# A change to a kernel

A Trainium2 kernel in raw Bass. Each change is traced through the code before it is run; then its result is given, and at the end why.

## The inputs

The reference program's inputs, by name, type and shape:

~~~text
x: float32 [32, 64, 288]
cond_1152: float32 [32, 288]
L0_cond_P: float32 [288, 64]
L0_cond_W: float32 [2016, 288]
L0_cond_b: float32 [2016]
L1_cond_W_qkv: float32 [288, 864]
L1_cond_b_qkv: float32 [864]
L1_cond_W_proj: float32 [288, 288]
L1_cond_b_proj: float32 [288]
L1_cond_W_fc1: float32 [288, 1152]
L1_cond_b_fc1: float32 [1152]
L1_cond_W_fc2: float32 [1152, 288]
L1_cond_b_fc2: float32 [288]
L1_cond_W_ada: float32 [288, 1728]
L1_cond_b_ada: float32 [1728]
~~~

## The kernel

This version passes the check below. Parts that the changes do not touch are left out, as marked.

~~~python
from contextlib import ExitStack
from math import factorial
import numpy as np
import concourse.bass as bass
from concourse import mybir
ALU = mybir.AluOpType
ACT = mybir.ActivationFunctionType
AX = mybir.AxisListType
F32 = mybir.dt.float32
B, L, C = 32, 64, 288
H, DH = 16, 18
D = 64
FF = 4 * C
KC, NK = 96, C // 96
NP = B // 2
G = 2
NG = NP // G
GT = G * 128
# ... lines 19 to 21 left out
SQUARINGS = 5
TERMS = 5
# ... lines 24 to 26 left out
C_ID = 0
C_ID2 = 128
C_M1 = C_ID2 + 64
C_M2 = C_M1 + 32
C_NGT = C_M2 + 32
C_LE = C_NGT + 64
C_LV = C_LE + 64
C_UP = C_LV + 6 * 64
# ... lines 35 to 42 stand in the diff
    c[i, C_ID + i] = 1
    c[i, C_ID2 + i % 64] = 1
    r, q = np.arange(32)[:, None], np.arange(32)[None, :]
    for p in range(4):
        top = p % 2 == 0
        c[32 * p:32 * p + 32, C_M1:C_M1 + 32] = (q > r) if top else -1.0 * (q < r)
        c[32 * p:32 * p + 32, C_M2:C_M2 + 32] = -1.0 * (q < r) if top else (q > r)
    i, j = np.arange(64)[:, None], np.arange(64)[None, :]
    c[:64, C_NGT:C_NGT + 64] = -1.0 * (i > j)
    c[:64, C_LE:C_LE + 64] = i <= j
    for level in range(6):
        s = 1 << level
        c[:64, C_LV + 64 * level:C_LV + 64 * level + 64] = ((i // s) % 2 == 0) & (j // s == i // s + 1)
    c[:64, C_UP:C_UP + 64] = j > i
# ... lines 57 to 63 stand in the diff
    with ExitStack() as ctx:
        def sb(name, shape):
            return ctx.enter_context(nc.sbuf_tensor(name, shape, F32))
        def sem(name):
            return ctx.enter_context(nc.semaphore(name))
        ps = ctx.enter_context(nc.psum_tensor("ps", [128, 8, 512], F32))
        cst = sb("cst", [128, NCONST])
# ... lines 71 to 75 left out
        wf1 = sb("wf1", [KC, NK, FF])
        wf2 = sb("wf2", [128, NF, C])
        bqs, bks = sb("bqs", [128, 4]), sb("bks", [128, 4])
        bvs, bps, bf2s = sb("bvs", [128, C]), sb("bps", [128, C]), sb("bf2s", [128, C])
        bf1s = sb("bf1s", [128, NF])
# ... lines 81 to 87 stand in the diff
        eT = sb("eT", [KC, NK, B])
        areaA = sb("areaA", [128, NK * NP * 128 + 768])
        xTs = areaA[0:KC, 0:NK * 2048].rearrange("p (k t) -> p k t", k=NK)
        hx = areaA[:, 0:NF * GT].rearrange("p (n t) -> p n t", n=NF)
        hg = areaA[:, NF * GT:2 * NF * GT].rearrange("p (n t) -> p n t", n=NF)
        hs = areaA[:, 2 * NF * GT:3 * NF * GT].rearrange("p (n t) -> p n t", n=NF)
        areaB = sb("areaB", [128, NK * 6 * C])
        wada = areaB[0:KC, :].rearrange("p (k n) -> p k n", k=NK)
        Pm = areaB[:, 0:2048].rearrange("p (r q m) -> p r q m", r=4, q=4)
        Pt = areaB[:, 2048:4096].rearrange("p (r q m) -> p r q m", r=4, q=4)
# ... lines 98 to 104 stand in the diff
        areaD = sb("areaD", [128, 2048])
        Fm = areaD[:, 0:1024].rearrange("p (n j) -> p n j", n=NP)
        Am = areaD[:, 1024:2048].rearrange("p (n j) -> p n j", n=NP)
        Vb = areaD[:, 0:G * 8 * 4 * VW].rearrange("p (g n b v) -> p g n b v", g=G, n=8, b=2)
        oN = areaD[:, 1216 + 0:1216 + G * 2 * 8 * DH].rearrange("p (g b n d) -> p g b n d", g=G, b=2, n=8)
        areaE = sb("areaE", [128, 2048])
        zT = areaE[:, 0:1024].rearrange("p (n t) -> p n t", n=NP)
        wT = areaE[:, 1024:2048].rearrange("p (n t) -> p n t", n=NP)
# ... lines 113 to 131 stand in the diff
        Z, Zt = sb("Z", [D, D]), sb("Zt", [D, D])
        Ztl = sb("Ztl", [D, 6, D])
        X, Xt = sb("X", [D, D]), sb("Xt", [D, D])
        P1, P2 = sb("P1", [D, D]), sb("P2", [D, D])
        tV = sb("tV", [D, D])
        Fq = sb("Fq", [D, 2, D])
        Us = sb("Us", [KC, NK, D])
        Ut = sb("Ut", [128, C])
        hT = sb("hT", [KC, NK, GT])
        xn = sb("xn", [128, G, C])
        st = sb("st", [128, G, 6])
        mv = sb("mv", [128, G, 2])
        ve = sb("ve", [128, G])
        held = sb("held", [1, 1])
# ... lines 146 to 152 stand in the diff
        ld_w, ld_m, ld_f = sem("ld_w"), sem("ld_m"), sem("ld_f")
        s_silu, s_exp = sem("s_silu"), sem("s_exp")
# ... lines 155 to 164 stand in the diff
        a_Q, a_q, a_K, a_k, a_V, a_v = (sem(n) for n in ("a_Q", "a_q", "a_K", "a_k", "a_V", "a_v"))
        a_S, a_mx, a_sub, a_exp, a_PT, a_pt = (sem(n) for n in ("a_S", "a_mx", "a_sub", "a_exp", "a_PT", "a_pt"))
        a_PV, a_rd, a_o, a_OT, a_ot, a_Y, a_y, a_res = (sem(n) for n in (
            "a_PV", "a_rd", "a_o", "a_OT", "a_ot", "a_Y", "a_y", "a_res"))
        s_vz = sem("s_vz")
        m_st, m_rs, m_xn, m_T, m_mod, m_hT = (sem(n) for n in ("m_st", "m_rs", "m_xn", "m_T", "m_mod", "m_hT"))
        m_F, m_sq, m_hx, m_in, m_th, m_g = (sem(n) for n in ("m_F", "m_sq", "m_hx", "m_in", "m_th", "m_g"))
        m_Y, m_y, m_res, m_out = (sem(n) for n in ("m_Y", "m_y", "m_res", "m_out"))
        out_t = out.rearrange("(n t) c -> t n c", t=128)
# ... lines 174 to 182 stand in the diff
            sp.dma_start(wada, Wada).then_inc(ld_ada, 16)
            sp.dma_start(bac[:], bada_col).then_inc(ld_ada, 16)
# ... lines 185 to 191 stand in the diff
            for b in range(2):
                for half in range(2):
                    at = 64 * b + 32 * half
                    sp.dma_start(Fm[at:at + 32], rows[b]).then_inc(ld_f, 16)
            with sp.Fori(0, NG) as u:
                sp.wait_ge(m_res, 2 * u + 2)
                sp.dma_start(out_t[:, bass.ds(G * u, G)], xs[:, bass.ds(G * u, G)]).then_inc(m_out, 16)
            sp.wait_ge(m_out, 16 * NG)
        @block.gpsimd
        def _(pool):
            for t, src in ((wq, Wq), (wk, Wk), (wv, Wv), (wp, Wp), (bqs, bq), (bks, bk), (bvs, bv), (bps, bp)):
# ... lines 203 to 213 stand in the diff
            def shift(mod, done, n, which, g):
                pool.wait_ge(mod, n)
                pool.tensor_tensor(hT[:].rearrange("p k (b t) -> p k b t", b=4),
                                   hT[:].rearrange("p k (b t) -> p k b t", b=4),
                                   adaT[:, which, :, bass.ds(4 * g, 4)].unsqueeze(3).broadcast_to([KC, NK, 4, L]),
                                   ALU.add).then_inc(done, 1)
            def residual(yready, done, n, g, gate):
                pool.wait_ge(yready, n)
                pool.tensor_tensor(tp[:], tp[:], gate[:, bass.ds(G * g, G)], ALU.mult).then_inc(done, 1)
                pool.wait_ge(done, 2 * n - 1)
                pool.tensor_tensor(xs[:, bass.ds(G * g, G)], xs[:, bass.ds(G * g, G)], tp[:], ALU.add).then_inc(done, 1)
# ... lines 225 to 250 left out
            with pool.Fori(1, NG - 1) as u:
                mstep(u, True, True)
            mstep(NG - 1, True, False)
            residual(m_y, m_res, NG, NG - 1, gate_m)
        @block.scalar
# ... lines 256 to 267 stand in the diff
                    nc.scalar.activation(kT[:, c], ps[:, 6 + c // 2, 256 * (c % 2):256 * (c % 2) + 256],
                                         ACT.Identity, bias=bks[:, c:c + 1]).then_inc(a_k, 1)
            def ot_out(n):
                act.wait_ge(a_OT, n)
                for g in range(G):
                    for q in range(2):
                        src = ps[0:72, 6 + g, :].rearrange("p (b q h t) -> p q h b t", b=2, q=2, h=2)[:, q]
                        nc.scalar.activation(oT[:, g, q].rearrange("p h (b t) -> p h b t", b=2), src,
                                             ACT.Copy).then_inc(a_ot, 1)
# ... lines 277 to 280 left out
            def pt_out(n):
                for r in range(4):
                    act.wait_ge(a_PT, 4 * n - 3 + r)
                    nc.scalar.activation(Pt[:, r].rearrange("p q m -> p (q m)"), ps[:, r, :], ACT.Copy).then_inc(a_pt, 1)
# ... lines 285 to 299 left out
            def mstep(u):
# ... lines 301 to 307 left out
                nc.scalar.activation(hs, hs, ACT.Tanh, scale=GELU_C).then_inc(m_th, 1)
# ... lines 309 to 311 left out
        def _(dve):
            v = nc.vector
            count = [0]
            def link(ins):
# ... lines 316 to 373 stand in the diff
            v.tensor_copy(Vn[:], ps[0:KC, 0, 0:NK * D].rearrange("p (k d) -> p k d", k=NK)).then_inc(s_dv, 1)
            link(v.tensor_scalar(tV[:], AT[:, 0:D], tauc[:, 0:1], None, ALU.mult))
            dve.wait_ge(s_pe, 2)
            link(v.tensor_scalar(Z[:], ps[0:D, 1, 0:D], tauc[:, 0:1], None, ALU.mult))
            link(v.tensor_tensor(Z[:], Z[:], cst[0:D, C_UP:C_UP + D], ALU.mult))
            v.tensor_tensor(Zl[:], Z[:].unsqueeze(1).broadcast_to([D, 6, D]),
                            cst[0:D, C_LV:C_LV + 384].rearrange("p (l j) -> p l j", l=6), ALU.mult).then_inc(s_dv, 1)
            dve.wait_ge(s_pe, 3)
            v.tensor_copy(Ztl[:], ps[0:D, 2, 0:384].rearrange("p (l j) -> p l j", l=6)).then_inc(s_dv, 1)
            v.tensor_tensor(X[:], i64, Zl[:, 0], ALU.subtract).then_inc(s_dv, 1)
            dve.wait_ge(s_dv, 3)
            v.tensor_tensor(Xt[:], i64, Ztl[:, 0], ALU.subtract).then_inc(s_dv, 1)
            for level in range(1, 6):
                dve.wait_ge(s_pe, 3 + 2 * level - 1)
                v.tensor_copy(P1[:], ps[0:D, 0, 0:D]).then_inc(s_dv, 1)
                v.tensor_copy(P2[:], ps[0:D, 0, D:2 * D]).then_inc(s_dv, 1)
                dve.wait_ge(s_pe, 3 + 2 * level)
                v.tensor_tensor(X[:], X[:], ps[0:D, 1, 0:D], ALU.subtract).then_inc(s_dv, 1)
                v.tensor_tensor(Xt[:], Xt[:], ps[0:D, 1, D:2 * D], ALU.subtract).then_inc(s_dv, 1)
            dve.wait_ge(s_pe, 14)
            v.tensor_copy(Fq[:, 0], ps[0:D, 2, 0:D]).then_inc(s_dv, 1)
            v.tensor_copy(Fq[:, 1], ps[0:D, 2, 0:D]).then_inc(s_dv, 1)
            dve.wait_ge(s_pe, 15)
            v.tensor_tensor(Us[:, 0], cst[0:KC, C_ID:C_ID + D], ps[0:KC, 3, 0:D], ALU.subtract).then_inc(s_dv, 1)
            v.tensor_scalar(Us[:, 1:3], ps[0:KC, 3, D:3 * D].rearrange("p (k d) -> p k d", k=2), -1.0, None,
                            ALU.mult).then_inc(s_dv, 1)
# ... lines 400 to 473 stand in the diff
            for h in range(2):
                dve.wait_ge(s_w, h + 1)
                v.tensor_scalar(wT[:, 8 * h:8 * h + 8], ps[:, 6 + h, :].rearrange("p (n t) -> p n t", n=8),
                                0.5, None, ALU.mult).then_inc(s_ws, 1)
            dve.wait_ge(ld_x, 16)
            for n in range(NP):
                dve.wait_ge(s_xr, n + 1)
                v.tensor_tensor(xs[:, n], xs[:, n], ps[:, n % 4, 0:C], ALU.add).then_inc(s_xrs, 1)
            v.memset(areaD[:, 0:G * 8 * 4 * VW], 0.0).then_inc(s_vz, 1)
# ... lines 483 to 487 left out
            dve.wait_ge(s_xrs, NP)
            def stats(stat, rstd, xnd, n, g):
                for t in range(G):
                    v.bn_stats(st[:, t], xs[:, bass.ds(G * g + t, 1)].rearrange("p a c -> p (a c)")).then_inc(stat[1], 1)
# ... lines 492 to 496 left out
                v.tensor_scalar(ve[:], mv[:, :, 1], LN_EPS, None, ALU.add).then_inc(stat[0], 1)
                dve.wait_ge(rstd, n)
                for t in range(G):
                    v.tensor_scalar(xn[:, t], xs[:, bass.ds(G * g + t, 1)].rearrange("p a c -> p (a c)"),
                                    mv[:, t, 0:1], rs[:, t:t + 1], ALU.subtract, ALU.mult).then_inc(xnd, 1)
            def scale(T, mod, n, which, g):
                dve.wait_ge(T, n)
                src = ps[0:KC, 4:6, :].rearrange("p b n -> p (b n)")[:, 0:NK * GT].rearrange(
                    "p (k b t) -> p k b t", k=NK, b=4)
                v.tensor_tensor(hT[:].rearrange("p k (b t) -> p k b t", b=4), src,
                                adaT[:, which, :, bass.ds(4 * g, 4)].unsqueeze(3).broadcast_to([KC, NK, 4, L]),
                                ALU.mult).then_inc(mod, 1)
            def q_out(n):
                dve.wait_ge(a_Q, n)
                for c in range(4):
                    v.tensor_scalar(qT[:, c], ps[:, 4 + c // 2, 256 * (c % 2):256 * (c % 2) + 256], bqs[:, c:c + 1],
                                    float(DH) ** -0.5, ALU.add, ALU.mult).then_inc(a_q, 1)
            def v_out(n):
                dve.wait_ge(a_V, n)
                for g in range(G):
                    for b in range(2):
                        at = slice(64 * b, 64 * b + 64)
                        v.tensor_tensor(
                            Vb[at, g, :, b].rearrange("p n (h v) -> p n h v", v=VW)[:, :, :, 0:DH],
                            ps[at, 6 + g, 0:C].rearrange("p (n h d) -> p n h d", n=8, h=2),
                            bvs[at, :].rearrange("p (n h d) -> p n h d", n=8, h=2), ALU.add).then_inc(a_v, 1)
            def maxima(n):
# ... lines 524 to 527 left out
                for r in range(4):
                    v.tensor_tensor(Pm[:, r].rearrange("p q (b m) -> p (q b) m", m=L), ps[:, r, :].rearrange("p (q m) -> p q m", m=L),
                                    mx[:, 8 * r:8 * r + 8].unsqueeze(2).broadcast_to([128, 8, L]),
                                    ALU.subtract).then_inc(a_sub, 1)
            def norm(n):
                for g in range(G):
                    dve.wait_ge(a_PV, 2 * n - 1 + g)
                    for h in range(2):
                        at = slice(64 * h, 64 * h + 64)
                        src = ps[at, 4 + 2 * g:6 + 2 * g, 0:304].rearrange("p q (r b v) -> p q r b v", r=4, b=2)
                        v.reciprocal(rden[at, 2 * g:2 * g + 2], src[:, :, :, :, h * VW + DH]).then_inc(a_rd, 1)
                    dve.wait_ge(a_rd, 4 * n - 2 + 2 * g)
                    for h in range(2):
                        at = slice(64 * h, 64 * h + 64)
                        for q in range(2):
                            src = ps[at, 4 + 2 * g + q, 0:304].rearrange("p (r b v) -> p r b v", r=4, b=2)
# ... lines 544 to 548 left out
            def proj_out(Y, y, res, n, bank, bias, half):
                dve.wait_ge(res, 2 * n - 2)
                for t in range(G):
                    dve.wait_ge(Y, G * n - 1 + t)
                if half is None:
                    v.tensor_tensor(tp[:], ps[:, bank:bank + 2, 0:C], bias[:].unsqueeze(1).broadcast_to([128, G, C]),
                                    ALU.add).then_inc(y, 1)
                else:
                    v.scalar_tensor_tensor(out=tp[:], in0=ps[:, bank:bank + 2, 0:C], scalar=half,
                                           in1=bias[:].unsqueeze(1).broadcast_to([128, G, C]),
                                           op0=ALU.mult, op1=ALU.add).then_inc(y, 1)
            A_ST = (a_st, dch2 := sem("a_bn"))
# ... lines 561 to 587 left out
            M_ST = (m_st, sem("m_bn"))
            stats(M_ST, m_rs, m_xn, 1, 0)
            scale(m_T, m_mod, 1, 3, 0)
            def mstep(u, prev, nxt):
# ... lines 592 to 597 left out
                v.tensor_scalar(hs[:], hs[:], GELU_A, 1.0, ALU.mult, ALU.add).then_inc(m_in, 1)
                dve.wait_ge(m_in, 2 * u + 1)
                dve.wait_ge(m_hx, 9 * u + 9)
                v.tensor_tensor(hs[:], hs[:], hx[:], ALU.mult).then_inc(m_in, 1)
# ... lines 602 to 606 left out
                v.scalar_tensor_tensor(out=hg[:], in0=hs[:], scalar=1.0, in1=hx[:], op0=ALU.add,
                                       op1=ALU.mult).then_inc(m_g, 1)
# ... lines 609 to 611 left out
            with dve.Fori(1, NG - 1) as u:
                mstep(u, True, True)
            mstep(NG - 1, True, False)
            proj_out(m_Y, m_y, m_res, NG, 6, bf2s, 0.5)
        @block.tensor
# ... lines 617 to 628 stand in the diff
                    for k in range(NK):
                        col = part * C + c * KC
                        ins = mm(ps[0:KC, 4, 32 * (NK * a + c):32 * (NK * a + c) + 32], wada[:, k, col:col + KC],
                                 sT[:, k], k == 0, k == NK - 1)
# ... lines 633 to 658 stand in the diff
            pe.wait_ge(s_dv, 1)
            for k in range(NK):
                ins = mm(ps[0:D, 1, 0:D], Vn[:, k], Vn[:, k], k == 0, k == NK - 1)
            ins.then_inc(s_pe, 1)
            pe.wait_ge(s_dv, 2)
            for level in range(6):
                ins = nc.tensor.transpose(ps[0:D, 2, D * level:D * level + D], Zl[:, level], i64)
            ins.then_inc(s_pe, 1)
            for level in range(1, 6):
                pe.wait_ge(s_dv, 5 + 4 * (level - 1))
                mm(ps[0:D, 0, 0:D], Ztl[:, level], X[:])
                mm(ps[0:D, 0, D:2 * D], Zl[:, level], Xt[:]).then_inc(s_pe, 1)
                pe.wait_ge(s_dv, 5 + 4 * (level - 1) + 2)
                mm(ps[0:D, 1, 0:D], Xt[:], P1[:])
                mm(ps[0:D, 1, D:2 * D], X[:], P2[:]).then_inc(s_pe, 1)
            pe.wait_ge(s_dv, 25)
            mm(ps[0:D, 2, 0:D], Xt[:], tV[:]).then_inc(s_pe, 1)
# ... lines 676 to 709 stand in the diff
                    for k in range(NK):
# ... lines 711 to 717 stand in the diff
                    for b in range(2):
                        at = slice(64 * b, 64 * b + 64)
                        ins = mm(ps[at, 6 + h, L * (n % 8):L * (n % 8) + L], Bm[at, n], zT[at, n])
                ins.then_inc(s_w, 1)
            for n in range(NP):
# ... lines 723 to 725 left out
                for b in range(2):
                    at = slice(64 * b, 64 * b + 64)
                    ins = mm(ps[at, n % 4, 0:C], wT[at, n], Ut[at])
                ins.then_inc(s_xr, 1)
            def turn(xnd, T, n):
                pe.wait_ge(xnd, G * n)
# ... lines 732 to 748 left out
            def scores(n):
                pe.wait_ge(a_q, 4 * n)
                pe.wait_ge(a_k, 4 * n)
                for t in range(G):
                    for q in range(2):
                        for b in range(2):
                            tok = slice(128 * t + 64 * b, 128 * t + 64 * b + 64)
                            at = 256 * t + 128 * q + 64 * b
# ... lines 757 to 865 left out
def kernel(x, cond_1152, L0_cond_P, L0_cond_W, L0_cond_b, L1_cond_W_qkv, L1_cond_b_qkv, L1_cond_W_proj,
# ... lines 867 to 871 left out
    def rep(a, n):
        return np.tile(np.asarray(a)[None], (n,) + (1,) * np.asarray(a).ndim)
# ... lines 874 to 883 left out
    fold_b = np.zeros((32, D), np.float32)
    for r in range(32):
        for c in range(D):
            if c != r:
                k = packed[r, c] if c > r else packed[32 + c, 32 + r]
                fold_w[r, c], fold_b[r, c] = Wr[k], br[k]
    Wqkv, bqkv = np.asarray(L1_cond_W_qkv), np.asarray(L1_cond_b_qkv)
    bada = np.asarray(L1_cond_b_ada).reshape(6, C)
    arrays = {
        "x": tokens,
        "xT": chunks(tokens.T),
# ... lines 895 to 904 stand in the diff
        "bk": heads(bqkv[None, C:2 * C]).reshape(4, 128).T,
        "Wv": chunks(Wqkv[:, 2 * C:]),
        "bv": rep(bqkv[2 * C:], 128),
        "Wp": np.asarray(L1_cond_W_proj).reshape(2, 4, 2, DH, C).transpose(1, 3, 0, 2, 4).reshape(72, 4, C),
        "bp": rep(L1_cond_b_proj, 128),
        "Wf1": chunks(np.asarray(L1_cond_W_fc1)),
# ... lines 911 to 926 left out
~~~

## The check

Each version is built for the chip and then run in the instruction-level simulator with its race detector on. The run must end, and the outputs must be finite and agree with the reference within bounds. A version can fail by a data race, a semaphore race, a deadlock, NaN or inf, wrong values, a read of memory that it has not written, or a refusal by the build. The simulator fills memory that was never written with NaN and refuses most reads of bytes that still belong to an earlier tile.

## Change 1, to the kernel above

~~~diff
--- before.py
+++ after.py
@@ -35,8 +35,17 @@
 C_EYE = C_UP + 64
 C_TINY = C_EYE + C
 C_HALF = C_TINY + 1
-C_ONE = C_HALF + 2
-NCONST = C_ONE + 1
+C_4I = C_HALF + 2
+C_2I = C_4I + 128
+C_N2I = C_2I + 128
+C_ONES = C_N2I + 128
+NCONST = C_ONES + B
+E_STAGES = 1 + (TERMS - 1) + 1 + SQUARINGS
+E_FIRST = 18
+QR_STEPS = 1 + 32 * 13 + 32 * 12 - 1
+FOLD_AT = 11
+def E_ACT(stage, q):
+    return 3 * (q + 1) if stage == 0 else 12 + 4 * (stage - 1) + q + 1
 def constants():
     c = np.zeros((128, NCONST), np.float32)
     i = np.arange(128)
@@ -57,7 +66,9 @@
     c[:64, C_EYE:C_EYE + C] = np.eye(64, C)
     c[:, C_TINY] = 1e-30
     c[:, C_HALF:C_HALF + 2] = -0.5
-    c[:, C_ONE] = 1
+    for at, value in ((C_4I, 4), (C_2I, 2), (C_N2I, -2)):
+        c[np.arange(128), at + np.arange(128)] = value
+    c[:, C_ONES:] = 1
     return c
 def cond_block_kernel(nc, x, xT, condT, PT_, Wfold, bfold, Wada, bada_col, bada_gate, Wq, Wk, bq, bk,
                       Wv, bv, Wp, bp, Wf1, bf1, Wf2, bf2, consts, scratch, out):
@@ -81,7 +92,7 @@
         gate_a = sb("gate_a", [128, NP, C])
         adaT = sb("adaT", [KC, 4, NK, B])
         bac = sb("bac", [KC, 4, NK])
-        bag = sb("bag", [B, 2, C])
+        bag = sb("bag", [1, 2, C])
         gates = sb("gates", [B, 2, C])
         cT = sb("cT", [KC, NK, B])
         sT = sb("sT", [KC, NK, B])
@@ -98,7 +109,7 @@
         oT = areaB[0:72, 4096:5120].rearrange("p (g q h t) -> p g q h t", g=G, q=2, h=2)
         areaC = sb("areaC", [128, NK * 2048 + 2048])
         wfold = areaC[0:KC, 0:NK * 2048].rearrange("p (k n) -> p k n", k=NK)
-        bfs = areaC[0:B, NK * 2048:NK * 2048 + 2048]
+        bfs = areaC[0:1, NK * 2048:NK * 2048 + 2048]
         gate_m = areaC[:, 0:NP * C].rearrange("p (n c) -> p n c", n=NP)
         XY = areaC[:, NP * C:NP * C + 2048].rearrange("p (n s j) -> p n s j", n=NP, s=2)
         Bm = areaC[:, NP * C + 2048:NP * C + 3072].rearrange("p (n j) -> p n j", n=NP)
@@ -113,19 +124,16 @@
         qT = areaE[:, 0:1024].rearrange("p (c t) -> p c t", c=4)
         kT = areaE[:, 1024:2048].rearrange("p (c t) -> p c t", c=4)
         vB = areaD[0:B, :]
-        sel = areaE[0:B, :]
         Ft = areaE[:, 0:1024].rearrange("p (n j) -> p n j", n=NP)
         cI = areaE[:, 1024:1664].rearrange("p (k s j) -> p k s j", k=TERMS, s=2)
         Zl = areaE[0:D, 1664:2048].rearrange("p (l j) -> p l j", l=6)
-        AT_ = sb("AT_", [128, C])
-        AT = AT_[0:D, :]
-        scr = sb("scr", [D, C])
-        selj = sb("selj", [128, D])
+        AT = sb("AT", [D, C])
+        tp = sb("tp", [128, G, C])
+        bc = tp[0:D, 0]
+        scr = tp[0:D, 1]
         TAU = sb("TAU", [D, D])
-        q_G_, q_al, q_m = sb("q_G_", [128, 1]), sb("q_al", [D, 1]), sb("q_m", [D, 1])
-        q_sq, q_sg, q_nb = sb("q_sq", [D, 1]), sb("q_sg", [D, 1]), sb("q_nb", [D, 1])
-        q_w, q_den, q_rd = sb("q_w", [D, 1]), sb("q_den", [D, 1]), sb("q_rd", [D, 1])
-        q_G = q_G_[0:D, :]
+        q_G, q_m, q_sg, q_se = (sb(n, [D, 1]) for n in ("q_G", "q_m", "q_sg", "q_se"))
+        q_sq, q_nb, q_w, q_den = (sb(n, [D, 1]) for n in ("q_sq", "q_nb", "q_w", "q_den"))
         q_t1, q_cf = sb("q_t1", [D, 1]), sb("q_cf", [D, 1])
         tauc = sb("tauc", [D, 1])
         Vn = sb("Vn", [KC, NK, D])
@@ -146,7 +154,6 @@
         rs = sb("rs", [128, G])
         mx = sb("mx", [128, 32])
         rden = sb("rden", [128, 4, 4, 2])
-        tp = sb("tp", [128, G, C])
         ident = cst[:, C_ID:C_ID + 128]
         i64 = cst[0:D, C_ID:C_ID + D]
         ld_c, ld_v, ld_ada, ld_q, ld_x, ld_xt = (sem(n) for n in ("ld_c", "ld_v", "ld_ada", "ld_q", "ld_x", "ld_xt"))
@@ -155,10 +162,10 @@
         s_vps, s_vsb, s_bounce = sem("s_vps"), sem("s_vsb"), sem("s_bounce")
         s_ada, s_adas, s_gps, s_gsb = sem("s_ada"), sem("s_adas"), sem("s_gps"), sem("s_gsb")
         s_gbc, s_gbs = sem("s_gbc"), sem("s_gbs")
-        s_zero = sem("s_zero")
-        s_sel, s_bc, q_dve, s_sig, q_act = (sem(n) for n in ("s_sel", "s_bc", "q_dve", "s_sig", "q_act"))
+        q_ch, q_sig, q_act = sem("q_ch"), sem("q_sig"), sem("q_act")
+        s_b1, s_ft, s_mk, s_ci, e_h, e_sum = (sem(n) for n in ("s_b1", "s_ft", "s_mk", "s_ci", "e_h", "e_sum"))
         s_pe, s_dv = sem("s_pe"), sem("s_dv")
-        s_am, e_pe, e_dv = sem("s_am"), sem("e_pe"), sem("e_dv")
+        s_am, e_pe, e_act = sem("s_am"), sem("e_pe"), sem("e_act")
         s_z, s_zs, s_w, s_ws, s_xr, s_xrs = (sem(n) for n in ("s_z", "s_zs", "s_w", "s_ws", "s_xr", "s_xrs"))
         dch = sem("dch")
         a_st, a_rs, a_xn, a_T, a_mod, a_hT = (sem(n) for n in ("a_st", "a_rs", "a_xn", "a_T", "a_mod", "a_hT"))
@@ -174,9 +181,9 @@
         block = ctx.enter_context(nc.Block())
         @block.sync
         def _(sp):
+            sp.dma_start(AT[:], PT_).then_inc(ld_q, 16)
+            sp.dma_start(cst[:], consts).then_inc(ld_q, 16)
             sp.dma_start(cT[:], condT).then_inc(ld_c, 16)
-            sp.dma_start(AT, PT_).then_inc(ld_q, 16)
-            sp.dma_start(cst[:], consts).then_inc(ld_q, 16)
             for h in range(2):
                 sp.dma_start(wfold[:, :, 1024 * h:1024 * h + 1024], Wfold[:, :, 1024 * h:1024 * h + 1024]).then_inc(ld_v, 16)
             sp.dma_start(bfs, bfold).then_inc(ld_v, 16)
@@ -185,7 +192,7 @@
             sp.dma_start(bag[:], bada_gate).then_inc(ld_ada, 16)
             sp.dma_start(xTs, xT).then_inc(ld_xt, 16)
             sp.dma_start(xs[:], x.rearrange("(n t) c -> t n c", t=128)).then_inc(ld_x, 16)
-            sp.wait_ge(s_vsb, 1)
+            sp.wait_ge(s_vsb, 4)
             sp.dma_start(scratch, vB).then_inc(s_bounce, 16)
             sp.wait_ge(s_bounce, 16)
             rows = scratch.rearrange("(n b) (r j) -> b r n j", b=2, j=D)
@@ -203,11 +210,41 @@
                 pool.dma_start(t[:], src).then_inc(ld_w, 16)
             for t, src in ((wf1, Wf1), (wf2, Wf2), (bf1s, bf1), (bf2s, bf2)):
                 pool.dma_start(t[:], src).then_inc(ld_m, 16)
+            pool.wait_ge(ld_ada, 48)
+            for a in (1, 3):
+                pool.tensor_scalar(bac[:, a], bac[:, a], 1.0, None, ALU.add).then_inc(s_b1, 1)
             pool.wait_ge(ld_q, 32)
-            with pool.Fori(0, D) as j:
-                pool.wait_ge(s_bc, j)
-                pool.wait_ge(s_sig, j)
-                pool.tensor_copy(selj[0:D], cst[0:D, bass.ds(C_ID + j, 1)].to_broadcast([D, D])).then_inc(s_sel, 1)
+            pool.wait_ge(ld_f, 64)
+            m1 = cst[:, C_M1:C_M1 + 32].unsqueeze(1).broadcast_to([128, NP, 32])
+            m2 = cst[:, C_M2:C_M2 + 32].unsqueeze(1).broadcast_to([128, NP, 32])
+            t1, t2 = XY[:, :, 0, 0:32], XY[:, :, 1, 0:32]
+            pool.tensor_tensor(t1, Fm[:, :, 0:32], m1, ALU.mult).then_inc(s_mk, 1)
+            pool.wait_ge(s_ft, 1)
+            pool.tensor_tensor(t2, Ft[:, :, 0:32], m2, ALU.mult).then_inc(s_mk, 1)
+            pool.wait_ge(s_mk, 2)
+            for b in range(2):
+                top, low = slice(64 * b, 64 * b + 32), slice(64 * b + 32, 64 * b + 64)
+                pool.tensor_tensor(Am[top, :, 0:32], t1[top], t2[top], ALU.add).then_inc(s_am, 1)
+                pool.wait_ge(s_am, 4 * b + 1)
+                pool.tensor_copy(Am[top, :, 32:64], Fm[top, :, 32:64]).then_inc(s_am, 1)
+                pool.wait_ge(s_am, 4 * b + 2)
+                pool.tensor_scalar(Am[low, :, 0:32], Ft[low, :, 32:64], -1.0, None, ALU.mult).then_inc(s_am, 1)
+                pool.wait_ge(s_am, 4 * b + 3)
+                pool.tensor_tensor(Am[low, :, 32:64], t1[low], t2[low], ALU.add).then_inc(s_am, 1)
+                pool.wait_ge(s_am, 4 * b + 4)
+            for k in range(TERMS):
+                for s in range(2):
+                    coef = float((-1) ** k / factorial(2 * k + s))
+                    pool.tensor_scalar(cI[:, k, s], cst[:, C_ID2:C_ID2 + D], coef, None, ALU.mult).then_inc(s_ci, 1)
+            pool.wait_ge(s_ci, 2 * TERMS)
+            for q in range(4):
+                pool.wait_ge(e_act, 3 * q + 3)
+                pool.tensor_tensor(XY[:, 4 * q:4 * q + 4], XY[:, 4 * q:4 * q + 4],
+                                   cI[:, TERMS - 1].unsqueeze(1).broadcast_to([128, 4, 2, D]), ALU.add).then_inc(e_h, 1)
+            for q in range(4):
+                pool.wait_ge(e_act, E_ACT(E_STAGES - 1, q))
+                pool.tensor_tensor(Bm[:, 4 * q:4 * q + 4], XY[:, 4 * q:4 * q + 4, 0], XY[:, 4 * q:4 * q + 4, 1],
+                                   ALU.add).then_inc(e_sum, 1)
             def rstd(stat, done, n):
                 pool.wait_ge(stat, n)
                 pool.tensor_tensor(rs[:], ve[:], cst[:, C_HALF:C_HALF + G], ALU.pow).then_inc(done, 1)
@@ -256,12 +293,58 @@
         def _(act):
             act.wait_ge(ld_c, 16)
             nc.scalar.activation(eT[:], cT[:], ACT.Exp, scale=-1.0).then_inc(s_exp, 1)
+            def skew_out(n):
+                act.wait_ge(s_vps, n + 1)
+                nc.scalar.activation(vB[:, 512 * n:512 * n + 512], ps[0:B, n, :], ACT.Copy,
+                                     scale=1.0 / (1 << SQUARINGS)).then_inc(s_vsb, 1)
+            def ada_out(a):
+                if a == 0:
+                    act.wait_ge(s_ada, 1)
+                    act.wait_ge(s_b1, 2)
+                for k in range(NK):
+                    at = 32 * (NK * a + k)
+                    nc.scalar.activation(adaT[:, a, k], ps[0:KC, 4, at:at + 32], ACT.Identity,
+                                         bias=bac[:, a, k:k + 1]).then_inc(s_adas, 1)
+            def gates_out():
+                act.wait_ge(s_gps, 1)
+                nc.scalar.activation(gates[:], ps[0:B, 5:7, 0:C], ACT.Copy).then_inc(s_gsb, 1)
+            def gate_out(n):
+                act.wait_ge(s_gbc, n + 1)
+                nc.scalar.activation((gate_a if n < NP else gate_m)[:, n % NP], ps[:, 4 + n % 4, 0:C],
+                                     ACT.Copy).then_inc(s_gbs, 1)
+            def exp_out(stage, q):
+                act.wait_ge(e_pe, 4 * stage + q + 1)
+                src = ps[:, q, :].rearrange("p (n s j) -> p n s j", n=4, s=2)
+                quarter = slice(4 * q, 4 * q + 4)
+                if stage == 0:
+                    src = ps[:, q, 0:4 * D].rearrange("p (n j) -> p n j", n=4)
+                    nc.scalar.activation(Bm[:, quarter], src, ACT.Copy).then_inc(e_act, 1)
+                    for s in range(2):
+                        coef = float((-1) ** TERMS / factorial(2 * TERMS + s))
+                        nc.scalar.activation(XY[:, quarter, s], src, ACT.Copy, scale=coef).then_inc(e_act, 1)
+                elif stage == TERMS - 1:
+                    nc.scalar.activation(XY[:, quarter], src, ACT.Copy, scale=2.0).then_inc(e_act, 1)
+                elif stage == TERMS:
+                    src = ps[:, q, 0:4 * D].rearrange("p (n j) -> p n j", n=4)
+                    nc.scalar.activation(XY[:, quarter, 1], src, ACT.Copy, scale=-1.0).then_inc(e_act, 1)
+                else:
+                    nc.scalar.activation(XY[:, quarter], src, ACT.Copy).then_inc(e_act, 1)
             act.wait_ge(ld_q, 32)
-            with act.Fori(0, D) as j:
-                act.wait_ge(s_sig, j + 1)
-                act.wait_ge(q_dve, 13 * j)
-                nc.scalar.activation(q_sq[:], ps[0:D, 7, 0:1], ACT.Sqrt, scale=4.0).then_inc(q_act, 1)
-                nc.scalar.activation(q_sg[:], ps[0:D, 7, 0:1], ACT.Identity, bias=cst[0:D, C_TINY:C_TINY + 1]).then_inc(q_act, 1)
+            for j in range(D):
+                act.wait_ge(q_sig, j + 1)
+                rows = slice(0, D) if j < 32 else slice(32, D)
+                nc.scalar.activation(q_sq[rows], q_sg[rows], ACT.Sqrt, scale=4.0).then_inc(q_act, 1)
+                if 3 <= j < 7:
+                    skew_out(j - 3)
+                if 7 <= j < 11:
+                    ada_out(j - 7)
+                if j == 9:
+                    gates_out()
+                if 10 <= j < 26:
+                    gate_out(2 * (j - 10))
+                    gate_out(2 * (j - 10) + 1)
+                if j >= E_FIRST and j < E_FIRST + 4 * E_STAGES:
+                    exp_out((j - E_FIRST) // 4, (j - E_FIRST) % 4)
             def k_out(n):
                 act.wait_ge(a_K, n)
                 for c in range(4):
@@ -316,58 +399,57 @@
                 count[0] += 1
                 ins.then_inc(dch, 1)
                 dve.wait_ge(dch, count[0])
-            for t in (AT_, selj, q_G_):
-                v.memset(t[D:128, :], 0.0).then_inc(s_zero, 1)
             dve.wait_ge(s_exp, 1)
             link(v.tensor_scalar(eT[:], eT[:], 1.0, None, ALU.add))
             link(v.reciprocal(eT[:], eT[:]))
             v.tensor_tensor(sT[:], eT[:], cT[:], ALU.mult).then_inc(s_silu, 1)
-            dve.wait_ge(s_vps, 1)
-            dve.wait_ge(ld_v, 48)
-            v.tensor_tensor(vB, ps[0:B, 0:4, :].rearrange("p b n -> p (b n)"), bfs, ALU.add).then_inc(s_vsb, 1)
-            dve.wait_ge(s_ada, 1)
-            dve.wait_ge(ld_ada, 48)
-            link(v.tensor_tensor(adaT[:], ps[0:KC, 4, 0:384].rearrange("p (a k b) -> p a k b", a=4, k=NK),
-                                 bac[:].unsqueeze(3).broadcast_to([KC, 4, NK, B]), ALU.add))
-            v.tensor_scalar(adaT[:, 1], adaT[:, 1], 1.0, None, ALU.add).then_inc(s_adas, 1)
-            v.tensor_scalar(adaT[:, 3], adaT[:, 3], 1.0, None, ALU.add).then_inc(s_adas, 1)
+            steps = [0]
+            def qr(ins):
+                steps[0] += 1
+                ins.then_inc(q_ch, 1)
+                return steps[0]
+            v.memset(TAU[:], 0.0).then_inc(q_ch, 1)
+            steps[0] = 1
             dve.wait_ge(ld_q, 32)
-            v.tensor_copy(sel.rearrange("p (b t) -> p b t", t=L),
-                          cst[0:B, C_ID:C_ID + B].unsqueeze(2).broadcast_to([B, B, L])).then_inc(s_gsb, 1)
-            dve.wait_ge(s_gps, 1)
-            v.tensor_tensor(gates[:], ps[0:B, 5:7, 0:C], bag[:], ALU.add).then_inc(s_gsb, 1)
-            for n in range(2 * NP):
-                dve.wait_ge(s_gbc, n + 1)
-                v.tensor_copy((gate_a if n < NP else gate_m)[:, n % NP], ps[:, n % 4, 0:C]).then_inc(s_gbs, 1)
-            dve.wait_ge(ld_q, 32)
-            with dve.Fori(0, D) as j:
-                bc = ps[0:D, 6, 0:C]
-                bj = ps[0:D, 6, bass.ds(j, 1)]
-                aj = AT[:, bass.ds(j, 1)]
-                dve.wait_ge(s_bc, j + 1)
-                v.tensor_tensor_reduce(out=scr[:], in0=AT, in1=bc, scale=1.0, scalar=0.0, op0=ALU.mult,
-                                       op1=ALU.add, accum_out=q_G).then_inc(q_dve, 1)
-                v.tensor_scalar(q_al[:], bj, 1.0, None, ALU.mult).then_inc(q_dve, 1)
-                v.tensor_scalar(q_m[:], bj, 0.0, -0.5, ALU.is_ge, ALU.add).then_inc(q_dve, 1)
-                dve.wait_ge(q_dve, 13 * j + 3)
-                v.tensor_scalar(bj, bj, 0.0, None, ALU.mult).then_inc(q_dve, 1)
-                dve.wait_ge(q_act, 2 * j + 1)
-                v.tensor_scalar(q_nb[:], q_m[:], q_sq[:, 0:1], None, ALU.mult).then_inc(q_dve, 1)
-                dve.wait_ge(q_dve, 13 * j + 5)
-                v.tensor_scalar(q_w[:], aj, q_nb[:, 0:1], q_G[:, 0:1], ALU.mult, ALU.add).then_inc(q_dve, 1)
-                dve.wait_ge(q_act, 2 * j + 2)
-                v.tensor_scalar(q_den[:], q_al[:], q_nb[:, 0:1], q_sg[:, 0:1], ALU.mult, ALU.add).then_inc(q_dve, 1)
-                dve.wait_ge(q_dve, 13 * j + 7)
-                v.reciprocal(q_rd[:], q_den[:]).then_inc(q_dve, 1)
-                v.tensor_scalar(q_t1[:], cst[0:D, bass.ds(C_ID + j, 1)], q_nb[:, 0:1], None, ALU.mult).then_inc(q_dve, 1)
-                dve.wait_ge(q_dve, 13 * j + 9)
-                v.tensor_scalar(aj, aj, cst[0:D, bass.ds(C_LE + j, 1)], q_t1[:, 0:1], ALU.mult, ALU.add).then_inc(q_dve, 1)
-                v.tensor_scalar(q_cf[:], q_w[:], q_rd[:, 0:1], cst[0:D, bass.ds(C_NGT + j, 1)], ALU.mult, ALU.mult).then_inc(q_dve, 1)
-                dve.wait_ge(q_dve, 13 * j + 11)
-                v.scalar_tensor_tensor(out=AT, in0=bc, scalar=q_cf[:, 0:1], in1=AT, op0=ALU.mult,
-                                       op1=ALU.add).then_inc(q_dve, 1)
-                v.tensor_scalar(TAU[:, bass.ds(j, 1)], q_rd[:], 1.0, None, ALU.mult).then_inc(q_dve, 1)
-            dve.wait_ge(q_dve, 13 * D)
+            updated = 1
+            for j in range(D):
+                rows = slice(0, D) if j < 32 else slice(32, D)
+                a, tail = AT[rows], bc[rows]
+                dve.wait_ge(q_ch, updated)
+                for at in ((0, 32) if j < 32 else (32,)):
+                    src = slice(32 * (j // 32), 32 * (j // 32) + 32)
+                    n = qr(v.stream_shuffle(bc[at:at + 32, j:C], AT[src, j:C], [j % 32] * 32))
+                dve.wait_ge(q_ch, n)
+                qr_sq = v.tensor_tensor_reduce(out=scr[rows, j:C], in0=tail[:, j:C], in1=tail[:, j:C], scale=1.0, scalar=0.0,
+                                               op0=ALU.mult, op1=ALU.add, accum_out=q_sg[rows])
+                qr_sq.then_inc(q_sig, 1)
+                dve.wait_ge(q_sig, j + 1)
+                dots = qr(v.tensor_tensor_reduce(out=scr[rows, j:C], in0=a[:, j:C], in1=tail[:, j:C], scale=1.0, scalar=0.0,
+                                                 op0=ALU.mult, op1=ALU.add, accum_out=q_G[rows]))
+                qr(v.tensor_scalar(q_se[rows], q_sg[rows], 1e-30, None, ALU.max))
+                half = qr(v.tensor_scalar(q_m[rows], tail[:, j:j + 1], 0.0, -0.5, ALU.is_ge, ALU.add))
+                dve.wait_ge(q_ch, half)
+                dve.wait_ge(q_act, j + 1)
+                n = qr(v.tensor_scalar(q_nb[rows], q_m[rows], q_sq[rows, 0:1], None, ALU.mult))
+                dve.wait_ge(q_ch, n)
+                n = qr(v.tensor_scalar(q_den[rows], tail[:, j:j + 1], q_nb[rows, 0:1], q_se[rows, 0:1], ALU.mult, ALU.add))
+                w = qr(v.tensor_scalar(q_w[rows], a[:, j:j + 1], q_nb[rows, 0:1], q_G[rows, 0:1], ALU.mult, ALU.add))
+                dve.wait_ge(q_ch, n)
+                n = qr(v.reciprocal(TAU[rows, j:j + 1], q_den[rows]))
+                t1 = qr(v.tensor_scalar(q_t1[rows], cst[rows, C_ID + j:C_ID + j + 1], q_nb[rows, 0:1], None, ALU.mult))
+                dve.wait_ge(q_ch, n)
+                n = qr(v.tensor_scalar(q_cf[rows], q_w[rows], TAU[rows, j:j + 1], cst[rows, C_NGT + j:C_NGT + j + 1],
+                                       ALU.mult, ALU.mult))
+                dve.wait_ge(q_ch, n)
+                if j < D - 1:
+                    updated = qr(v.scalar_tensor_tensor(out=a[:, j + 1:C], in0=tail[:, j + 1:C], scalar=q_cf[rows, 0:1],
+                                                        in1=a[:, j + 1:C], op0=ALU.mult, op1=ALU.add))
+                qr(v.tensor_scalar(a[:, j:j + 1], a[:, j:j + 1], cst[rows, C_LE + j:C_LE + j + 1], q_t1[rows, 0:1],
+                                   ALU.mult, ALU.add))
+                if j == FOLD_AT:
+                    dve.wait_ge(ld_f, 64)
+                    v.transpose(Ft.rearrange("p n j -> p (n j)"), Fm.rearrange("p n j -> p (n j)")).then_inc(s_ft, 1)
+            dve.wait_ge(q_ch, steps[0])
             link(v.tensor_tensor_reduce(out=scr[:, 0:D], in0=TAU[:], in1=i64, scale=1.0, scalar=0.0, op0=ALU.mult,
                                         op1=ALU.add, accum_out=tauc[:]))
             dve.wait_ge(s_pe, 1)
@@ -400,74 +482,6 @@
             v.tensor_scalar(Ut[:], ps[:, 4, 0:C], -1.0, None, ALU.mult).then_inc(s_dv, 1)
             dve.wait_ge(s_dv, 30)
             v.tensor_tensor(Ut[:, 0:D], Ut[:, 0:D], cst[:, C_ID2:C_ID2 + D], ALU.add).then_inc(s_dv, 1)
-            for k in range(TERMS):
-                for s in range(2):
-                    coef = float((-1) ** k / factorial(2 * k + s))
-                    v.tensor_scalar(cI[:, k, s], cst[:, C_ID2:C_ID2 + D], coef, None, ALU.mult).then_inc(e_dv, 1)
-            dve.wait_ge(ld_f, 64)
-            scaled = 1.0 / (1 << SQUARINGS)
-            link(v.tensor_scalar(Fm[:], Fm[:], scaled, None, ALU.mult))
-            link(v.transpose(Ft.rearrange("p n j -> p (n j)"), Fm.rearrange("p n j -> p (n j)")))
-            m1 = cst[:, C_M1:C_M1 + 32].unsqueeze(1).broadcast_to([128, NP, 32])
-            m2 = cst[:, C_M2:C_M2 + 32].unsqueeze(1).broadcast_to([128, NP, 32])
-            link(v.tensor_tensor(XY[:, :, 0, 0:32], Fm[:, :, 0:32], m1, ALU.mult))
-            link(v.tensor_tensor(XY[:, :, 1, 0:32], Ft[:, :, 0:32], m2, ALU.mult))
-            link(v.tensor_tensor(XY[:, :, 0, 32:64], XY[:, :, 0, 0:32], XY[:, :, 1, 0:32], ALU.add))
-            for b in range(2):
-                top, low = slice(64 * b, 64 * b + 32), slice(64 * b + 32, 64 * b + 64)
-                v.tensor_copy(Am[top, :, 0:32], XY[top, :, 0, 32:64]).then_inc(s_am, 1)
-                v.tensor_copy(Am[top, :, 32:64], Fm[top, :, 32:64]).then_inc(s_am, 1)
-                v.tensor_scalar(Am[low, :, 0:32], Ft[low, :, 32:64], -1.0, None, ALU.mult).then_inc(s_am, 1)
-                v.tensor_copy(Am[low, :, 32:64], XY[low, :, 0, 32:64]).then_inc(s_am, 1)
-            dve.wait_ge(s_am, 8)
-            base = 2 * TERMS
-            hv = lambda t, h: t[:, 8 * h:8 * h + 8]
-            pb = lambda h: ps[:, 2 * h:2 * h + 2, :].rearrange("p b n -> p (b n)")
-            for h in range(2):
-                dve.wait_ge(e_pe, h + 1)
-                v.tensor_copy(hv(Bm, h), pb(h)[:, 0:512].rearrange("p (n j) -> p n j", n=8)).then_inc(e_dv, 1)
-                dve.wait_ge(e_dv, base + 4 * h + 1)
-                for s in range(2):
-                    k = TERMS
-                    coef = float((-1) ** k / factorial(2 * k + s))
-                    v.tensor_scalar(hv(XY, h)[:, :, s], hv(Bm, h), coef, None, ALU.mult).then_inc(e_dv, 1)
-                dve.wait_ge(e_dv, base + 4 * h + 3)
-                v.tensor_tensor(hv(XY, h), hv(XY, h), cI[:, TERMS - 1].unsqueeze(1).broadcast_to([128, 8, 2, D]),
-                                ALU.add).then_inc(e_dv, 1)
-            base += 8
-            n_pe = 2
-            for k in range(TERMS - 2, 0, -1):
-                for h in range(2):
-                    n_pe += 1
-                    dve.wait_ge(e_pe, n_pe)
-                    v.tensor_tensor(hv(XY, h), pb(h).rearrange("p (n s j) -> p n s j", n=8, s=2),
-                                    cI[:, k].unsqueeze(1).broadcast_to([128, 8, 2, D]), ALU.add).then_inc(e_dv, 1)
-            base += 2 * (TERMS - 2)
-            for h in range(2):
-                n_pe += 1
-                dve.wait_ge(e_pe, n_pe)
-                v.tensor_scalar(hv(XY, h), pb(h).rearrange("p (n s j) -> p n s j", n=8, s=2), 2.0, None,
-                                ALU.mult).then_inc(e_dv, 1)
-            base += 2
-            for h in range(2):
-                n_pe += 1
-                dve.wait_ge(e_pe, n_pe)
-                v.scalar_tensor_tensor(out=hv(XY, h)[:, :, 1], in0=hv(Am, h), scalar=2.0,
-                                       in1=pb(h)[:, 0:512].rearrange("p (n j) -> p n j", n=8),
-                                       op0=ALU.mult, op1=ALU.subtract).then_inc(e_dv, 1)
-            base += 2
-            for k in range(SQUARINGS):
-                for h in range(2):
-                    n_pe += 1
-                    dve.wait_ge(e_pe, n_pe)
-                    p4 = pb(h).rearrange("p (n s j) -> p n s j", n=8, s=2)
-                    for s in range(2):
-                        v.scalar_tensor_tensor(out=hv(XY, h)[:, :, s], in0=hv(XY, h)[:, :, s],
-                                               scalar=4.0 if s == 0 else 2.0, in1=p4[:, :, s],
-                                               op0=ALU.mult, op1=ALU.add).then_inc(e_dv, 1)
-            base += 4 * SQUARINGS
-            dve.wait_ge(e_dv, base)
-            v.tensor_tensor(Bm[:], XY[:, :, 0], XY[:, :, 1], ALU.add).then_inc(e_dv, 1)
             for h in range(2):
                 dve.wait_ge(s_z, h + 1)
                 v.tensor_copy(zT[:, 8 * h:8 * h + 8], ps[:, 4 + h, :].rearrange("p (n t) -> p n t", n=8)).then_inc(s_zs, 1)
@@ -617,12 +631,14 @@
         def _(pe):
             def mm(out_, lhsT, rhs, first=True, last=True):
                 return nc.tensor.matmul(out_, lhsT, rhs, start=first, stop=last)
+            ones = cst[0:1, C_ONES:C_ONES + B]
+            pe.wait_ge(ld_q, 32)
             pe.wait_ge(s_silu, 1)
             pe.wait_ge(ld_v, 48)
             for n in range(4):
                 for k in range(NK):
-                    ins = mm(ps[0:B, n, :], sT[:, k], wfold[:, k, 512 * n:512 * n + 512], k == 0, k == NK - 1)
-            ins.then_inc(s_vps, 1)
+                    mm(ps[0:B, n, :], sT[:, k], wfold[:, k, 512 * n:512 * n + 512], k == 0, False)
+                mm(ps[0:B, n, :], ones, bfs[:, 512 * n:512 * n + 512], False, True).then_inc(s_vps, 1)
             pe.wait_ge(ld_ada, 48)
             for a, part in enumerate((0, 1, 3, 4)):
                 for c in range(NK):
@@ -633,26 +649,57 @@
             ins.then_inc(s_ada, 1)
             for n, part in enumerate((2, 5)):
                 for k in range(NK):
-                    ins = mm(ps[0:B, 5 + n, 0:C], sT[:, k], wada[:, k, part * C:part * C + C], k == 0, k == NK - 1)
+                    mm(ps[0:B, 5 + n, 0:C], sT[:, k], wada[:, k, part * C:part * C + C], k == 0, False)
+                ins = mm(ps[0:B, 5 + n, 0:C], ones, bag[:, n], False, True)
             ins.then_inc(s_gps, 1)
-            pe.wait_ge(s_gsb, 2)
-            pe.wait_ge(s_vsb, 1)
-            pe.wait_ge(ld_q, 32)
+            pe.wait_ge(s_gsb, 1)
+            pe.wait_ge(s_adas, 4 * NK)
             for n in range(2 * NP):
                 if n >= 4:
                     pe.wait_ge(s_gbs, n - 3)
                 p = n % NP
-                mm(ps[:, n % 4, 0:C], sel[:, 128 * p:128 * p + 128], gates[:, n // NP]).then_inc(s_gbc, 1)
-            pe.wait_ge(s_zero, 3)
-            with pe.Fori(0, D) as j:
-                pe.wait_ge(s_sel, j + 1)
-                pe.wait_ge(q_dve, 13 * j)
-                mm(ps[0:D, 6, 0:C], selj[:], AT_[:]).then_inc(s_bc, 1)
-                pe.wait_ge(q_dve, 13 * j + 1)
-                pe.wait_ge(q_act, 2 * j)
-                mm(ps[0:D, 7, 0:1], selj[:], q_G_[:]).then_inc(s_sig, 1)
-            pe.wait_ge(q_dve, 13 * D)
+                for b in range(2):
+                    one = cst[0:B, C_ID + 2 * p + b:C_ID + 2 * p + b + 1].broadcast_to([B, L])
+                    ins = mm(ps[64 * b:64 * b + 64, 4 + n % 4, 0:C], one, gates[:, n // NP])
+                ins.then_inc(s_gbc, 1)
+            def product(left, right, width, q, added):
+                for lhs, rhs, out_ in added:
+                    nc.tensor.matmul(out_, lhs, rhs, start=rhs is added[0][1], stop=False, skip_group_check=True)
+                for n in range(4):
+                    for b in range(2):
+                        at = slice(64 * b, 64 * b + 64)
+                        ins = nc.tensor.matmul(ps[at, q, width * n:width * n + width], left[at, 4 * q + n],
+                                               right[at, 4 * q + n], start=not added and n == 0, stop=True,
+                                               skip_group_check=True)
+                ins.then_inc(e_pe, 1)
+            pe.wait_ge(s_am, 8)
+            pe.wait_ge(s_vsb, 4)
+            for stage in range(E_STAGES):
+                for q in range(4):
+                    bank = ps[:, q, :].rearrange("p (n s j) -> p n s j", n=4, s=2)
+                    mine = slice(4 * q, 4 * q + 4)
+                    if stage == 0:
+                        product(Am, Am, D, q, [])
+                        continue
+                    if stage == 1:
+                        pe.wait_ge(e_h, q + 1)
+                    else:
+                        pe.wait_ge(e_act, E_ACT(stage - 1, q))
+                    if stage < TERMS:
+                        k = TERMS - 1 - stage
+                        added = [] if k == 0 else [
+                            (ident, cI[:, k].unsqueeze(1).broadcast_to([128, 4, 2, D]), bank)]
+                        product(Bm, XY, 2 * D, q, added)
+                    elif stage == TERMS:
+                        product(Am, XY[:, :, 1], D, q,
+                                [(cst[:, C_N2I:C_N2I + 128], Am[:, mine], ps[:, q, 0:4 * D].rearrange("p (n j) -> p n j", n=4))])
+                    else:
+                        product(XY[:, :, 0], XY, 2 * D, q,
+                                [(cst[:, C_4I:C_4I + 128], XY[:, mine, 0], bank[:, :, 0]),
+                                 (cst[:, C_2I:C_2I + 128], XY[:, mine, 1], bank[:, :, 1])])
+            pe.wait_ge(q_ch, QR_STEPS)
             pe.wait_ge(s_gbs, 2 * NP)
+            pe.wait_ge(e_act, E_ACT(E_STAGES - 1, 3))
             for k in range(NK):
                 ins = nc.tensor.transpose(ps[0:KC, 0, D * k:D * k + D], AT[:, KC * k:KC * k + KC], i64)
             ins.then_inc(s_pe, 1)
@@ -676,34 +723,7 @@
             pe.wait_ge(s_dv, 27)
             for k in range(NK):
                 mm(ps[0:KC, 3, D * k:D * k + D], AT[:, KC * k:KC * k + KC], Fq[:, 0])
-            mm(ps[:, 4, 0:C], Fq[:].rearrange("p a b -> p (a b)"), AT).then_inc(s_pe, 1)
-            def products(left, right, width, h):
-                for n in range(8):
-                    for b in range(2):
-                        at = slice(64 * b, 64 * b + 64)
-                        o = ps[at, 2 * h + n * width // 512, n * width % 512:n * width % 512 + width]
-                        ins = mm(o, left[at, 8 * h + n], right[at, 8 * h + n])
-                ins.then_inc(e_pe, 1)
-            done = 2 * TERMS
-            pe.wait_ge(s_am, 8)
-            pe.wait_ge(s_dv, 31)
-            for h in range(2):
-                products(Am, Am, D, h)
-            for k in range(TERMS - 2, -1, -1):
-                for h in range(2):
-                    pe.wait_ge(e_dv, done + (4 * h + 4 if k == TERMS - 2 else h + 1))
-                    products(Bm, XY, 2 * D, h)
-                done += 8 if k == TERMS - 2 else 2
-            for h in range(2):
-                pe.wait_ge(e_dv, done + h + 1)
-                products(Am, XY[:, :, 1], D, h)
-            done += 2
-            for k in range(SQUARINGS):
-                for h in range(2):
-                    pe.wait_ge(e_dv, done + (h + 1 if k == 0 else 2 * h + 2))
-                    products(XY[:, :, 0], XY, 2 * D, h)
-                done += 2 if k == 0 else 4
-            done += 4
+            mm(ps[:, 4, 0:C], Fq[:].rearrange("p a b -> p (a b)"), AT[:]).then_inc(s_pe, 1)
             pe.wait_ge(ld_xt, 16)
             for h in range(2):
                 for b in range(2):
@@ -711,7 +731,7 @@
                         rhs = xTs[:, k].rearrange("p (n b t) -> p b n t", b=2, t=L)[:, b, 8 * h:8 * h + 8]
                         ins = mm(ps[64 * b:64 * b + 64, 4 + h, :], Us[:, k], rhs, k == 0, k == NK - 1)
                 ins.then_inc(s_z, 1)
-            pe.wait_ge(e_dv, done + 1)
+            pe.wait_ge(e_sum, 4)
             for h in range(2):
                 pe.wait_ge(s_zs, h + 1)
                 for n in range(8 * h, 8 * h + 8):
@@ -895,10 +915,10 @@
         "condT": chunks(np.asarray(cond_1152).T),
         "PT": np.asarray(L0_cond_P).T,
         "Wfold": chunks(fold_w.reshape(2048, C).T),
-        "bfold": rep(fold_b.reshape(2048), B),
+        "bfold": fold_b.reshape(1, 2048),
         "Wada": chunks(np.asarray(L1_cond_W_ada)),
         "bada_col": bada[[0, 1, 3, 4]].reshape(4, NK, KC).transpose(2, 0, 1),
-        "bada_gate": rep(bada[[2, 5]], B),
+        "bada_gate": bada[[2, 5]][None],
         "Wq": chunks(heads(Wqkv[:, 0:C])),
         "Wk": chunks(heads(Wqkv[:, C:2 * C])),
         "bq": heads(bqkv[None, 0:C]).reshape(4, 128).T,
~~~

### Trace

1. Hunks in order.
 - Constants: C_4I, C_2I, C_N2I, C_ONES replace C_ONE; E_STAGES, E_FIRST, QR_STEPS, FOLD_AT and E_ACT are new.
 - Buffers: `bag` and `bfs` shrink to one partition. `sel`, `selj`, `scr`, `q_al` and `q_rd` go. `bc` and `scr` are now views of `tp`.
 - Semaphores: q_ch, q_sig, s_b1, s_ft, s_mk, s_ci, e_h, e_sum and e_act arrive; q_dve, s_bc, s_sig, s_sel, s_zero and e_dv go.
 - Sync: AT and cst load first; the bounce waits `s_vsb` 4.
 - Pool: adds 1 to bac, builds Am and cI, adds the Horner term and forms the final Bm.
 - ACT: an unrolled loop over j with skew_out (banks 0-3), ada_out (4), gates_out (5, 6), gate_out (4-7) and exp_out (0-3).
 - DVE: an unrolled QR with stream_shuffle, and the transpose at j = 11; its exponential block goes.
 - PE: bias matmuls with `ones`, gate broadcasts in banks 4-7 and `product` over 11 stages; the old products go.
 - Host: bfold and bada_gate become one row.

2. Space. NCONST grows by 128*3 + 32 - 1 = 415 words, 1660 bytes. `scr` (1152 bytes) and `selj` (256) go, with a few [D, 1] tiles. The growth is a few hundred bytes at most.

3. Is the QR count right? For j < 32 there are two shuffles, then dots, q_se, q_m, q_nb, q_den, q_w, reciprocal, q_t1, q_cf, the update and the column write: 13. For j >= 32 there is one shuffle: 12. At j = 63 the update is absent. The memset adds 1. The sum is 1 + 416 + 384 - 1 = 800, equal to QR_STEPS.

4. Is the QR ordered and right? The shuffle waits `updated`, so the update's write of AT and its read of bc are done. The last write of step j touches only column j, while step j+1 reads from column j+1. `q_sg` is read by ACT after q_sig j+1, and DVE waits q_act j+1 before q_nb, hence before the next write of `q_sg`. `q_w` is issued before the reciprocal whose count is awaited ahead of q_cf. q_t1 precedes q_cf, whose count is awaited before the column write. For j >= 32, rows 0-31 would get a coefficient of 0 from C_NGT and a factor of 1 from C_LE, so skipping them changes nothing. The two SBUF inputs of each two-input instruction start in the same quadrant, since both are sliced with `rows`. TAU's skipped rows are zeroed by the memset.

5. Bias matmuls. `ones` is cst[0:1, ...] of width 32 and `bfs` is [1, 512] per bank, giving [32, 512] in one bank. PE waits ld_q 32 and ld_v 48 first. `bag[:, n]` is [1, 288] into banks 5 and 6, after ld_ada 48. The group opens with start at k = 0 and the ones matmul accumulates. The Trainium skill's PSUM page allows that, as no second group is open in the bank.

6. First ACT trips. At j = 3 to 6, skew_out waits s_vps 1 to 4, all raised by PE before any wait on ACT. The bounce needs s_vsb 4, reached at j = 6. DVE waits ld_f 64 at j = 11, so this closes: ACT passes j = 6 with only q_sig 7. The 1/32 scale moves from Fm to this copy.

7. Do Pool's writes in areaC overlap live data? XY is words 4608-6655, over wfold (0-6143) and bfs (6144-8191). Pool starts after ld_f 64, which follows s_vsb 4 and so s_vps 4, when PE has finished with both. gate_m (0-4607) is written by ACT only after s_gbc, later in PE's order than the fold.

8. ada and gates. At j = 7, ada_out(0) waits s_ada 1 and s_b1 2. Pool raises s_b1 after ld_ada alone. At j = 9 gates_out waits s_gps 1. At j = 10 ada_out(3) comes before gate_out(0), so s_adas reaches 12 = 4 * NK. PE then passes `pe.wait_ge(s_adas, 4 * NK)` and raises s_gbc. Banks 4, 5 and 6 have been read before being overwritten.

9. The gate pipeline. PE runs `for n in range(2 * NP)`, 32 trips, with `pe.wait_ge(s_gbs, n - 3)` from n = 4. ACT runs gate_out(2*(j-10)) and the next for `10 <= j < 26`, ending each j with s_gbs = 2*(j-9):
 - j = 10: s_gbs 2; PE may reach n = 5.
 - j = 17: s_gbs 16; PE may reach n = 19.
 - j = 18: gate_out(16) and gate_out(17), s_gbs 18; PE may issue n = 21 and waits at n = 22 for 19.
 - j = 25: gate_out(30) and gate_out(31), s_gbs 32.

10. Does something else on ACT intervene between j = 18 and j = 25? E_FIRST is 18, so in the same trip j = 18, after the two gate_outs, ACT calls exp_out(0, 0). Its first line is `act.wait_ge(e_pe, 4 * stage + q + 1)`, a wait for e_pe 1. The only increment of e_pe is `ins.then_inc(e_pe, 1)` inside `product`, and the first `product(Am, Am, D, q, [])` stands after PE's whole gate loop.

11. Can PE reach it? It must issue n = 31, which needs s_gbs 28, raised by gate_out(27) at j = 18 + 5 = 23. ACT is held at j = 18 for e_pe 1. PE is held at n = 22 for s_gbs 19, which gate_out(18) raises at j = 19. Each waits for the other. The skill's overview gives each engine its own instruction stream. TensorE's reordering is only an LDWEIGHTS pulled ahead, and its matmuls stay in program order, so no product can pass the gate wait. The cycle holds for every timing.

12. The other engines. ACT's sqrt for j = 18 comes before its block, so q_act reaches 19. DVE finishes j = 18 and stops at j = 19 on q_act 20. Pool completes Am and cI, then stops at e_act 3. Neither raises s_gbs or e_pe, so nothing breaks the cycle.

13. Remaining places. Am has eight increments in order, matching s_am 8. E_ACT is consistent: stage 0 gives three per quarter, 12 in all, then one each. `e_h` is waited per quarter. Squaring forms 4X + XX and 2Y + XY through C_4I and C_2I, and stage TERMS gives -(AP - 2A) through C_N2I and scale -1. These agree with the removed DVE code but are never reached beyond the block.

14. Weighing. The fold, the bounce, the QR and the early ACT trips close. The ACT/PE cycle at j = 18 and n = 22 is certain on every schedule and is met before any exponential product. A build refusal of the one-partition matmul, the zero-step stationary operand or the shuffle is the remaining alternative; no printed line points to one. The forecast is a hang.

Verdict before the run: it deadlocks (chance of passing: 3 in 100).

### Result

The version deadlocked.

~~~text
DeadlockException: Deadlock detected!
simulate(): machine quiescent with 76 timeline(s) still parked — deadlock:
  core 0 I-1201: parked on SemWait { wait: SyncWait { sync_type: semaphore, id: 122, ant_name: Some("q_act"), wait_mode: sem_ge_imm, wait_value: Some(20), wait_reg: None }, receive_overhead_ns: 7 }
  core 0 I-145: parked on SemWait { wait: SyncWait { sync_type: semaphore, id: 133, ant_name: Some("e_act"), wait_mode: sem_ge_imm, wait_value: Some(3), wait_reg: None }, receive_overhead_ns: 35 }
[cut]
~~~

## Trying a fix

Steps 9 to 11 found it, step 12 the printed waits: `q_act` 20 is DVE's at j = 19, `e_act` 3 Pool's; the cut part likely holds `e_pe` 1 and `s_gbs` 19. All 32 `gate_out` calls must precede j = 18; moving `E_FIRST` to 26 would overrun D.

~~~diff
--- before.py
+++ after.py
@@ -341,7 +341,7 @@
                 if j == 9:
                     gates_out()
-                if 10 <= j < 26:
-                    gate_out(2 * (j - 10))
-                    gate_out(2 * (j - 10) + 1)
+                if 10 <= j < E_FIRST:
+                    for n in range(4 * (j - 10), 4 * (j - 10) + 4):
+                        gate_out(n)
                 if j >= E_FIRST and j < E_FIRST + 4 * E_STAGES:
                     exp_out((j - E_FIRST) // 4, (j - E_FIRST) % 4)
~~~

Four gate copies per trip over j = 10 to 17 give `s_gbs` 32 before the first `exp_out`, so PE leaves its gate loop and reaches `product`. Each `gate_out(n)` needs only `s_gbs` n - 3, already raised. The 44 exponential calls still end at j = 61, and no buffer is added. The risk is a second fault in the exponential stages or the QR tail, which the hang hid; their counts and signs agree on paper. Chance of passing: 86 in 100.

The patched version failed with a data race.

~~~text
RaceCondition: Single-core race (core 0)
WRITE(Us) without proper synchronization with prior op READ(Us) which is PE instruction #579, but this WRITE is only synchronized with PE instructions through #569.
Prior Instruction I-3402 :  PE Matmult out=[dt.float32@ps_set+264704:[[4096, 64], [1, 512]]] in=[dt.float32@areaA_set+1088:[[6912, 96], [128, 8], [1, 64]], dt.float32@Us_set:[[192, 96], [1, 64]]] start_tensor_calc=True stop_tensor_calc=False tile_size=(128, 64) tile_position=(0, 64) 
Current Instruction I-2244 : DVE TensorTensor wait:S[s_pe]>=15 out=[dt.float32@Us_set:[[192, 96], [1, 64]]] in=[dt.float32@cst_set:[[1539, 96], [1, 64]], dt.float32@ps_set+1536:[[4096, 96], [1, 64]]] op=AluOpType.subtract  update:S[s_dv]++1
~~~

### A second try, on top of the first

The first fault is gone: the exponential stages no longer hang, and a race that the hang hid shows. DVE's I-2244 writes `Us[:, 0]` after `s_pe` 15, while PE's I-3402, a matmul of the `s_z` loop, reads `Us` with nothing ordering the two. The change deleted `pe.wait_ge(s_dv, 31)` together with the old products, and only `pe.wait_ge(ld_xt, 16)` remains ahead of the loop. Recount: `Fq` brings `s_dv` to 27, the two writes of `Us` to 29, `Ut` to 30 and its correction to 31. A wait for 29 would cover `Us`, but `Ut` is read from bank 4, which the loop overwrites, and the later `s_xr` matmuls read the corrected `Ut`. Restoring 31 before the loop covers all three.

~~~diff
--- before.py
+++ after.py
@@ -725,4 +725,5 @@
                 mm(ps[0:KC, 3, D * k:D * k + D], AT[:, KC * k:KC * k + KC], Fq[:, 0])
             mm(ps[:, 4, 0:C], Fq[:].rearrange("p a b -> p (a b)"), AT[:]).then_inc(s_pe, 1)
+            pe.wait_ge(s_dv, 31)
             pe.wait_ge(ld_xt, 16)
             for h in range(2):
~~~

DVE reaches `s_dv` 31 needing only `s_pe` 15, which PE raises just before this wait, so no cycle arises. `Us`, `Ut` and bank 4 are then ordered ahead of both the `s_z` and `s_xr` matmuls. The other deleted waits have replacements: `e_sum` 4 for the final `Bm`, `s_am` 8 for `Am`, `e_act` for the banks. What remains is a hidden race or wrong values in the later, partly unprinted phases, which seems less likely than a pass. Chance of passing: 86 in 100.

The patched version passed the check.

The pass confirms the two edits together; the patched version was not run on a chip. The patch keeps the change but for its `gate_out` schedule and the deleted wait for `s_dv` 31. "All 32 `gate_out` calls must precede j = 18" is false: `gate_out(27)` gives the `s_gbs` 28 that n = 31 needs. A wait for 30 would order `Us` and bank 4; 31 also holds the `s_z` matmuls for the correction of `Ut`.

## Why change 1 failed

Each stream runs its waits in program order; the Trainium skill's overview gives each engine its own stream, so a chip would hang too (not run). Before the change DVE made every gate copy ahead of its exponential work. Across engines, a read follows a write only through a wait. The old wait for `s_dv` 31, ahead of the old products, had covered the later `s_z` loop as well.

The trace in hindsight. The forecast was right. Steps 9 to 11 decided it, and step 12 predicted both printed waits, `q_act` 20 and `e_act` 3. Step 13 is thin: it never follows the removed `pe.wait_ge(s_dv, 31)`, and the run after the first patch failed there, on `Us`. The doubt in step 14 about a build refusal is settled, since the program reached simulation and the patched version passed.

To carry over. When one in-order engine interleaves two services for another by loop trip, compute how far the first has advanced when the second first waits. Check that the other engine can reach its producing instruction with only that many increments. When a block is deleted, check what its waits also ordered for the code after it.
